# A change to a kernel

A Trainium2 kernel in Tile for eight cores. Each change is traced through the code before it is run; then its result is given, and at the end why.

## The inputs

From the reference program:

~~~python
kernel_name = 'mk_seq_postln_d2_jaxref_r8_84590e'
~~~

The reference program's inputs, by name, type and shape, before any split over the cores:

~~~text
L0_attn_x: bfloat16 [4, 1024, 128]
L0_attn_wq: bfloat16 [128, 1024]
L0_attn_wk_down: bfloat16 [128, 64]
L0_attn_wv_down: bfloat16 [128, 64]
L0_attn_wk_up: bfloat16 [32, 128]
L0_attn_wv_up: bfloat16 [32, 128]
L0_attn_wo: bfloat16 [1024, 128]
L0_ffn_rhs: bfloat16 [128, 128]
L1_attn_W_KQV: bfloat16 [384, 128]
L1_attn_W_O: bfloat16 [128, 128]
L1_ffn_W1: bfloat16 [512, 128]
L1_ffn_b1: bfloat16 [512]
L1_ffn_W2: bfloat16 [128, 512]
L1_ffn_b2: bfloat16 [128]
~~~

## The kernel

This version passes the check below. Parts that the changes do not touch are left out, as marked.

~~~python
import numpy as np
import concourse.bass as bass
import concourse.tile as tile
from concourse import mybir
from concourse.libnrt import (
    TRN2_NUM_CORES_PER_NODE,
    PhysicalAddress,
    get_dma_mask_from_physical,
    logical_to_physical_core_id,
)
BF = mybir.dt.bfloat16
F32 = mybir.dt.float32
ACTF = mybir.ActivationFunctionType
ALU = mybir.AluOpType
AX = mybir.AxisListType
ENG = mybir.EngineType
NODE = TRN2_NUM_CORES_PER_NODE
EPS = 1e-5
FC = 1
MAGIC = 12582912.0
GROUPS = [list(range(8))]
def input_shard_spec():
    return {}
def _phys_of(node_parity):
    return [logical_to_physical_core_id(lg, node_parity, trn_type="TRN2") for lg in range(NODE)]
def _bits(mask):
    return [e for e in range(16) if mask >> e & 1]
def _tables():
    import ml_dtypes
# ... lines 30 to 34 left out
    mask[0] = np.concatenate([np.tile(own, (1, 2)), np.tile(strict, (1, 2))], axis=0)
    mask[1] = np.concatenate([np.tile(own, (1, 2)), np.tile(own, (1, 2))], axis=0)
# ... lines 37 to 40 left out
    fr = np.tile(fr, (16, 1))
# ... lines 42 to 46 left out
    bsel = np.repeat(np.eye(4, dtype=np.float32)[:, :, None], 128, axis=2).astype(bf)
    return bsel, np.where(mask > 0, 0.0, -1e38).astype(bf), cs.astype(bf), qsel.astype(bf)
LAT = {
    ("PE", "DVE"): 200, ("PE", "ACT"): 200, ("PE", "POOL"): 200, ("DVE", "PE"): 178, ("ACT", "PE"): 176, ("POOL", "PE"): 170,
    ("ACT", "DVE"): 155, ("DVE", "ACT"): 170, ("DVE", "DVE"): 127, ("POOL", "DVE"): 75, ("DVE", "POOL"): 155,
    ("POOL", "POOL"): 100, ("PE", "PE"): 0, ("ACT", "ACT"): 0, ("POOL", "ACT"): 100, ("ACT", "POOL"): 155,
}
class Op:
    def __init__(self, eng, dur, fn, deps, acq, rel, ready, bias):
        self.eng, self.dur, self.fn, self.acq, self.rel, self.ready, self.bias = eng, dur, fn, acq, rel, ready, bias
        self.alts = None
        if isinstance(eng, dict):
            self.alts, self.eng = eng, next(iter(eng))
            self.dur = eng[self.eng]
        self.deps = [d if isinstance(d, tuple) else (d, None) for d in deps if d is not None]
        self.users = []
        self.rank = None
class Hold:
    def __init__(self, kind):
        self.kinds = (kind,) if isinstance(kind, str) else kind
        self.kind, self.slot, self.left = None, None, 0
class Planner:
    def __init__(self, slots):
        self.ops = []
        self.bias = 0
        self.slots = {k: list(range(n)) for k, n in slots.items()}
    def op(self, eng, dur, fn, *deps, acq=None, rel=None, ready=0):
        if eng == "PE" and dur not in (328, 263, 262, 150):
            dur = int(dur * 0.62)
        o = Op(eng, dur, fn, deps, acq, rel, ready, self.bias)
        if rel is not None:
            rel.left += 1
        for d, _ in o.deps:
            d.users.append(o)
        self.ops.append(o)
        return o
    def lat(self, d, o, extra):
        return LAT[(d.eng, o.eng)] if extra is None else extra
    def pick(self, hold):
        for n, k in enumerate(hold.kinds):
            if len(self.slots[k]) > n:
                return k
        return None
    def run(self):
        for o in reversed(self.ops):
# ... lines 92 to 98 left out
        waiting = {}
        for eng in ("PE", "DVE", "POOL", "ACT"):
            waiting[eng] = [o for o in self.ops if eng == o.eng or (o.alts and eng in o.alts)]
            free[eng] = 0
        for o in self.ops:
# ... lines 104 to 106 left out
        while left:
# ... lines 108 to 118 left out
            for eng, lst in waiting.items():
# ... lines 120 to 123 left out
                for o in lst:
                    if any(d.end is None for d, _ in o.deps):
                        continue
                    rt = max([o.ready] + [d.end + self.lat(d, o, e) for d, e in o.deps])
                    if rt > t:
                        nxt.append(rt)
                        continue
                    if o.acq is not None and self.pick(o.acq) is None:
                        continue
                    cand.append(o)
                if cand:
                    o = max(cand, key=lambda c: c.rank + c.bias)
                    for l in waiting.values():
                        if o in l:
                            l.remove(o)
                    if o.alts:
                        o.eng, o.dur = eng, o.alts[eng]
                    if o.acq is not None:
                        o.acq.kind = self.pick(o.acq)
                        o.acq.slot = self.slots[o.acq.kind].pop(0)
                    self.current = o.acq or o.rel
                    o.fn(eng) if o.alts else o.fn()
                    o.start, o.end = t, t + o.dur
                    free[eng] = o.end
# ... lines 148 to 155 left out
def kernel(tc: tile.TileContext, ins: dict, outs: list) -> None:
# ... lines 157 to 165 left out
    def pool(**kw):
        g = tc.tile_pool(**kw)
        pools.append(g)
        return g.__enter__()
    K = pool(name="konst", bufs=1)
    W = pool(name="work", bufs=4)
    PP = pool(name="probs", bufs=6)
    PS = pool(name="psum", bufs=1, space=bass.MemoryType.PSUM)
    s_tiles = [PS.tile([128, 2, 512], F32, tag=f"S{i}", name=f"S{i}") for i in range(3)]
    acc_t = PS.tile([128, 512], F32, tag="acc", name="acc")
    mt_t = PS.tile([128, 512], F32, tag="mt", name="mt")
    V, A, G, T = nc.vector, nc.scalar, nc.gpsimd, nc.tensor
    def as_bf(ap):
        return ap.bitcast(BF)
    def acopy(dst, src):
        A.activation(dst, src, ACTF.Copy)
    def mm(o, l, r, start=True, stop=True, skip=False):
        T.matmul(o, lhsT=l, rhs=r, start=start, stop=stop, skip_group_check=skip)
# ... lines 184 to 186 left out
    xk = K.tile([128, 8, 128], BF, name="xk")
    xv = x.rearrange("b (kb r two) d -> b two r kb d", two=2, r=64)
    ident = K.tile([128, 128], BF, name="ident")
    wq = K.tile([128, 1024], BF, name="wq")
    wku = K.tile([32, 128], BF, name="wku")
    wvu = K.tile([32, 128], BF, name="wvu")
    wkd = K.tile([128, 64], BF, name="wkd")
    wvd = K.tile([128, 64], BF, name="wvd")
    xres = K.tile([128, 4, 128], BF, name="xres")
    wo = K.tile([128, 8, 128], BF, name="wo")
    rhs = K.tile([128, 128], BF, name="rhs")
    wkqv = K.tile([128, 3, 128], BF, name="wkqv")
    wo1 = K.tile([128, 128], BF, name="wo1")
    w1 = K.tile([128, 4, 128], BF, name="w1")
    w2 = K.tile([128, 512], BF, name="w2")
    b1r = K.tile([4, 128], BF, name="b1r")
    bsel = K.tile([4, 4, 128], BF, name="bsel")
    b1T = K.tile([128, 4], F32, name="b1T")
    b2 = K.tile([1, 128], BF, name="b2")
    maskt = K.tile([128, 128], BF, name="maskt")
    csT = K.tile([128, 2, 2, 4, 128], BF, name="csT")
    qself = K.tile([128, 4], BF, name="qself")
    warm = K.tile([1, 2], F32, name="warm")
    V.memset(warm[:], 0.0)
    A.dma_start(out=wq[:], in_=ins["L0_attn_wq"][:, :])
    A.activation(warm[:, 0:1], warm[:, 1:2], ACTF.Exp)
    A.dma_start(out=wkd[:], in_=ins["L0_attn_wk_down"][:, :])
# ... lines 214 to 217 left out
    nc.sync.dma_start(out=xk[64:128, 2:8], in_=xv[bass.ds(bat_s, 1), bass.ds(1 - par_s, 1), :, 2:8, :])
    G.memset(ident[:], 1.0)
    G.affine_select(
        out=ident[:], in_=ident[:], pattern=[[1, 128]], compare_op=ALU.is_equal, fill=0.0, base=0, channel_multiplier=-1
    )
    G.dma_start(out=wku[:], in_=ins["L0_attn_wk_up"][:, :])
    G.dma_start(out=wvu[:], in_=ins["L0_attn_wv_up"][:, :])
    G.dma_start(out=rhs[:], in_=ins["L0_ffn_rhs"][:, :])
# ... lines 226 to 239 left out
    pd = [K.tile([128, 2, 2, 256], BF, name=f"pd{i}") for i in range(4)]
    v0 = K.tile([128, 8, 2, 33], BF, name="v0")
    v1 = K.tile([128, 8, 16, 9], BF, name="v1")
    neghalf = K.tile([128, 1], F32, name="neghalf")
    ones_f = K.tile([128, 128], F32, name="ones_f")
    ones_b = K.tile([1, 128], BF, name="ones_b")
    ones_c = K.tile([128, 1], BF, name="ones_c")
    x2T = K.tile([128, 4, 2, 128], BF, name="x2T")
    every = [K.tile([128, 8, 128 if c != FC else 130], BF, name=f"every{c}") for c in range(4)]
    recs = K.tile([128, 96], F32, name="recs")
    safe = K.tile([128, 2, 96], F32, name="safe")
    flagf = K.tile([1, 1], F32, name="flagf")
    flag = K.tile([1, 1], mybir.dt.int32, name="flag")
    for t in pd:
        G.memset(t[:, :, :, 0:64], 0.0)
    G.memset(v0[:, :, :, 32:33], 1.0)
    G.memset(neghalf[:], -0.5)
    G.memset(ones_f[:], 1.0)
    G.memset(ones_b[:], 1.0)
    G.memset(ones_c[:], 1.0)
    G.memset(v1[:, :, :, 8:9], 1.0)
    for t in every:
        V.memset(t[:], 0.0)
    P = Planner({"S": 3, "mt": 1})
    op = P.op
    def copy_op(n, dst, src, *deps, alts=("DVE", "ACT"), **kw):
        durs = {"DVE": 65 + n, "ACT": 52 + 0.833 * n}
        def f(eng):
            (V.tensor_copy if eng == "DVE" else acopy)(dst() if callable(dst) else dst, src())
        return op({e: int(durs[e]) for e in alts}, 0, f, *deps, **kw)
    def M():
        h = P.current
        return mt_t if h is None or h.kind == "mt" else s_tiles[h.slot][:, 0, :]
    def S(h):
        return s_tiles[h.slot]
    xT = K.tile([128, 8, 2, 64], BF, name="xT")
    wkuT = K.tile([128, 32], BF, name="wkuT")
    wqT = [K.tile([128, 4, 128], BF, name=f"wqT{i}") for i in range(2)]
    wqk = K.tile([128, 4, 2, 2, 32], BF, name="wqk")
    wkd4 = K.tile([128, 2, 2, 32], BF, name="wkd4")
    for dup in range(2):
        op("DVE", 85, lambda dup=dup: V.tensor_copy(wkd4[:, :, dup, :], wkd[:].rearrange("p (g l) -> p g l", g=2)), ready=3200)
    wkd_op = P.ops[-1]
    hq = Hold("S")
    def f():
        for h in range(8):
            T.transpose(as_bf(S(hq)[:, h // 4, 128 * (h % 4) // 2 : 128 * (h % 4) // 2 + 64]), wq[:, h * 128 : (h + 1) * 128], ident[:])
    o_wqT = op("PE", 856, f, acq=hq, ready=3150)
    hk = Hold("mt")
    o_kuT = op("PE", 107, lambda: T.transpose(as_bf(mt_t[:, 0:16]), wku[:], ident[0:32, 0:32]), acq=hk, ready=3300)
    c_kuT = op("DVE", 85, lambda: V.tensor_copy(wkuT[:], as_bf(mt_t[:, 0:16])), o_kuT, rel=hk)
    c_wq0 = op("DVE", 331, lambda: V.tensor_copy(wqT[0][:].rearrange("p a b -> p (a b)"), as_bf(S(hq)[:, 0, 0:256])), o_wqT, rel=hq)
    c_wq1 = op("ACT", 478, lambda: acopy(wqT[1][:].rearrange("p a b -> p (a b)"), as_bf(S(hq)[:, 1, 0:256])), o_wqT, rel=hq)
    hx0 = Hold("S")
    def f():
        for i in range(2):
            T.transpose(as_bf(S(hx0)[:, 0, 64 * i : 64 * i + 64]), xk[:, i, :], ident[:])
    o_x0 = op("PE", 214, f, acq=hx0, ready=4650)
    c_x0 = op("DVE", 198, lambda: V.tensor_copy(xT[:, 0:2].rearrange("p a h r -> p (a h r)"), as_bf(S(hx0)[:, 0, 0:128])), o_x0, rel=hx0)
    hqk = Hold("S")
    def f():
        for h in range(8):
            for i in range(2):
                mm(S(hqk)[:, i, 32 * h : 32 * h + 32], wqT[h // 4][:, h % 4, :], wkuT[:])
    o_qk = op("PE", 432, f, c_wq0, c_wq1, c_kuT, acq=hqk)
    def qk_src(i):
        return S(hqk)[:, i, 0:256].rearrange("p (g j l) -> p j g l", g=2, l=32)
    c_qk0 = op("DVE", 331, lambda: V.tensor_copy(wqk[:, :, :, 0, :], qk_src(0)), o_qk, rel=hqk)
    c_qk1 = op("ACT", 264, lambda: acopy(wqk[:, :, :, 1, :], qk_src(1)), o_qk, rel=hqk)
    hx1 = Hold("S")
    def f():
        for i in range(6):
            T.transpose(as_bf(S(hx1)[:, 0, 64 * i : 64 * i + 64]), xk[:, 2 + i, :], ident[:])
    o_x1 = op("PE", 642, f, acq=hx1, ready=6200)
    c_x1 = [
        copy_op(
            128, xT[:, 2 * c : 2 * c + 2].rearrange("p a h r -> p (a h r)"),
            lambda c=c: as_bf(S(hx1)[:, 0, 128 * (c - 1) : 128 * c]), o_x1, rel=hx1,
        )
        for c in range(1, 4)
    ]
    k0 = K.tile([128, 2, 1024], BF, name="k0")
    V.memset(k0[:], 0.0)
    q0 = K.tile([128, 4, 4, 128], BF, name="q0")
    K0, Q0, V0 = [None] * 4, [None] * 4, [None] * 4
    def proj0(c):
        xdep = [c_x0] if c == 0 else [c_x1[c - 1]]
        h1, h2 = Hold("mt" if c == 0 else "S"), Hold("S")
        def b1_():
            return mt_t if c == 0 else S(h1)[:, 0, :]
        def f():
            t = b1_()
            mm(t[:, 0:256], wkd4[:].rearrange("p g u l -> p (g u l)"), xT[:, 2 * c : 2 * c + 2].rearrange("p a h r -> p (a h r)"))
            for i in range(2):
                mm(t[:, 256 + 64 * i : 320 + 64 * i], xT[:, 2 * c + i].rearrange("p h r -> p (h r)"), wvd[:])
        o = op("PE", 320, f, *xdep, wkd_op, acq=h1, ready=4650)
        K0[c] = [
            copy_op(
                256, k0[64 * g : 64 * g + 32, g, c * 256 : (c + 1) * 256], lambda g=g: b1_()[64 * g : 64 * g + 32, 0:256], o, rel=h1
            )
            for g in range(2)
        ]
        V0[c] = copy_op(
            128, v0[:, 2 * c : 2 * c + 2, :, 0:32], lambda: b1_()[:, 256:384].rearrange("p (a g l) -> p a g l", a=2, g=2), o, rel=h1
        )
        def f():
            for j in range(4):
                mm(
                    S(h2)[:, j // 2, 128 * (j % 2) : 128 * (j % 2) + 128],
                    wqk[:, j].rearrange("p g u l -> p (g u l)"),
                    xT[:, 2 * c : 2 * c + 2, 0, :],
                )
        o = op("PE", 428, f, *xdep, c_qk0, c_qk1, acq=h2)
        Q0[c] = [
            copy_op(
                256, q0[:, c, 2 * j2 : 2 * j2 + 2].rearrange("p j r -> p (j r)"), lambda j2=j2: S(h2)[:, j2, 0:256], o, rel=h2
            )
            for j2 in range(2)
        ]
    for c in range(4):
        proj0(c)
    wvo = K.tile([128, 2, 128], BF, name="wvo")
    rhsq = K.tile([128, 128], BF, name="rhsq")
    rsc_b = K.tile([128, 128], F32, name="rsc_b")
    wvuT = K.tile([128, 32], BF, name="wvuT")
    rT = K.tile([128, 128], BF, name="rT")
    def vop(dur, fn, *deps, **kw):
        return op("DVE", dur, fn, *deps, **kw)
    def quantize_ops(src, dep, n, wd):
        am = W.tile([128, 1], F32, tag="am" + n, name="am")
        sc = W.tile([128, 1], F32, tag="sc" + n, name="sc")
        ri = W.tile([128, 1], F32, tag="ri" + n, name="ri")
        y = W.tile([128, 128], F32, tag="qy" + n, name="qy")
        q = W.tile([128, 128], BF, tag="qq" + n, name="qq")
        o = vop(202, lambda: V.tensor_reduce(am[:], src, axis=AX.X, op=ALU.max, apply_absolute_value=True), dep)
        o = osc = vop(69, lambda: V.tensor_scalar(sc[:], am[:], 1e-12, 1.0 / 127.0, op0=ALU.max, op1=ALU.mult), o)
        o = vop(75, lambda: V.reciprocal(ri[:], sc[:]), o)
        o = vop(196, lambda: V.tensor_scalar(y[:], src, ri[:, 0:1], MAGIC, op0=ALU.mult, op1=ALU.add), o)
        o = vop(135, lambda: V.tensor_scalar(y[:], y[:], MAGIC + 127.0, MAGIC - 127.0, op0=ALU.min, op1=ALU.max), o)
        o = op(
            {"DVE": 135, "POOL": 230}, 0,
            lambda eng: (V if eng == "DVE" else G).tensor_scalar(q[:], y[:], MAGIC, None, op0=ALU.subtract), o,
        )
        return o, osc, sc, q
    hA = Hold("S")
    def f():
        T.transpose(as_bf(S(hA)[:, 0, 0:16]), wvu[:], ident[0:32, 0:32])
        T.transpose(as_bf(S(hA)[:, 0, 64:128]), rhs[:], ident[:])
    o = op("PE", 134, f, acq=hA, ready=5900)
    c_vu = copy_op(32, wvuT[:], lambda: as_bf(S(hA)[:, 0, 0:16]), o, rel=hA)
    c_rT = copy_op(128, rT[:], lambda: as_bf(S(hA)[:, 0, 64:128]), o, rel=hA)
    o_rq, o_rsc, rsc, rq = quantize_ops(rT[:], c_rT, "r", 0)
    dg = K.tile([128, 128], F32, name="dg")
    o_dg = op("POOL", 400, lambda: G.tensor_scalar(dg[:], ident[:], rsc[:, 0:1], None, op0=ALU.mult), o_rsc)
    hB = Hold("S")
    def f():
        for g in range(2):
            for h in range(4):
                mm(S(hB)[32 * h : 32 * h + 32, 0, 128 * g : 128 * g + 128], wvuT[:], wo[:, 4 * g + h, :], skip=True)
    o = op("PE", 323, f, c_vu, acq=hB, ready=8000)
    c_wvo = copy_op(256, wvo[:].rearrange("p g d -> p (g d)"), lambda: S(hB)[:, 0, 0:256], o, rel=hB)
    hC = Hold("S")
    def f():
        T.transpose(as_bf(S(hC)[:, 0, 0:64]), rq[:], ident[:])
        mm(S(hC)[:, 0, 128:256], ones_f[:], dg[:])
    o = op("PE", 533, f, o_rq, o_dg, acq=hC)
    c_rq = copy_op(128, rhsq[:], lambda: as_bf(S(hC)[:, 0, 0:64]), o, rel=hC)
    c_rsc = copy_op(128, rsc_b[:], lambda: S(hC)[:, 0, 128:256], o, rel=hC)
    qsel_b = K.tile([128, 4, 128], BF, name="qsel_b")
    o_qs = op(
        "POOL", 900, lambda: G.tensor_copy(qsel_b[:], qself[:].unsqueeze(2).to_broadcast([128, 4, 128])), ready=9000
    )
    wT1 = K.tile([128, 5, 128], BF, name="wT1")
    wo1T = K.tile([128, 128], BF, name="wo1T")
    hD = Hold("S")
    def f():
        for i in range(4):
            T.transpose(as_bf(S(hD)[:, 0, 64 * i : 64 * i + 64]), wkqv[:, i, :] if i < 3 else wo1[:], ident[:])
    o = op("PE", 428, f, acq=hD, ready=9000)
    c_wT = copy_op(
        384, wT1[:, 0:5:2, :], lambda: as_bf(S(hD)[:, 0, 0:192]).rearrange("p (a b) -> p a b", b=128), o, rel=hD
    )
    c_wo1 = copy_op(128, wo1T[:], lambda: as_bf(S(hD)[:, 0, 192:256]), o, rel=hD)
    c_rot = None
    for i in range(2):
        d2 = wT1[:, 2 * i + 1, :].rearrange("p (a two) -> p a two", two=2)
        s2 = wT1[:, 2 * i, :].rearrange("p (a two) -> p a two", two=2)
        op("POOL", 332, lambda d2=d2, s2=s2: G.tensor_scalar(d2[:, :, 0], s2[:, :, 1], -1.0, None, op0=ALU.mult), c_wT)
        c_rot = op("POOL", 176, lambda d2=d2, s2=s2: G.tensor_copy(d2[:, :, 1], s2[:, :, 0]), c_wT, (c_rot, 0) if c_rot else None)
    w1T = K.tile([128, 4, 128], BF, name="w1T")
    w2T = K.tile([128, 4, 128], BF, name="w2T")
    c_ffw = {}
    def ternary(key, src, dst, rdy):
        n = key
        rs = K.tile([128, 1], F32, name="rs" + n)
        th = K.tile([128, 3], F32, name="th" + n)
        lo = K.tile([128, 512], BF, name="lo" + n)
        hi = K.tile([128, 512], BF, name="hi" + n)
        wt = K.tile([128, 512], BF, name="wt" + n)
        o = vop(602, lambda: V.tensor_reduce(rs[:], src, axis=AX.X, op=ALU.add, apply_absolute_value=True), ready=rdy)
        h = Hold(("mt", "S"))
        o = op("PE", 60, lambda: mm(M()[:, 0:1], ones_f[:], rs[:]), o, acq=h)
        o = vop(69, lambda: V.tensor_scalar(th[:, 0:1], M()[:, 0:1], 1.0 / 65536.0, 1e-8, op0=ALU.mult, op1=ALU.max), o, rel=h)
        o1 = vop(69, lambda: V.tensor_scalar(th[:, 1:2], th[:, 0:1], -0.5, None, op0=ALU.mult), o)
        o2 = vop(69, lambda: V.tensor_scalar(th[:, 2:3], th[:, 0:1], 0.5, None, op0=ALU.mult), o)
        o1 = vop(263, lambda: V.tensor_scalar(lo[:], src, th[:, 1:2], None, op0=ALU.is_lt), o1)
        o2 = vop(263, lambda: V.tensor_scalar(hi[:], src, th[:, 2:3], None, op0=ALU.is_gt), o2)
        o = vop(335, lambda: V.tensor_tensor(wt[:], hi[:], lo[:], op=ALU.subtract), o1, o2)
        h = Hold(("mt", "S"))
        def f():
            for i in range(4):
                T.transpose(as_bf(M()[:, 64 * i : 64 * i + 64]), wt[:, i * 128 : (i + 1) * 128], ident[:])
        o = op("PE", 428, f, o, acq=h)
        c_ffw[key] = vop(331, lambda: V.tensor_copy(dst[:].rearrange("p a b -> p (a b)"), as_bf(M()[:, 0:256])), o, rel=h)
    P.bias = 10000
    hb1 = Hold(("mt", "S"))
    o = op("PE", 60, lambda: T.transpose(as_bf(M()[:, 0:2]), b1r[:], ident[0:4, 0:4]), acq=hb1, ready=12500)
    c_b1 = op("DVE", 70, lambda: V.tensor_copy(b1T[:], as_bf(M()[:, 0:2])), o, rel=hb1)
    ternary("w1", w1[:].rearrange("p a b -> p (a b)"), w1T, 40000)
    ternary("w2", w2[:], w2T, 40000)
    P.bias = 0
    def layernorm_ops(src, dst, dep, n, psum=False, rel=None):
        st = W.tile([128, 6], F32, tag="st" + n, name="st")
        mv = W.tile([128, 2], F32, tag="mv" + n, name="mv")
        rs = W.tile([128, 1], F32, tag="rs" + n, name="rs")
        o = vop(202, lambda: V.bn_stats(st[:], src()), dep)
        o = vop(75, lambda: V.bn_aggr(mv[:], st[:]), o)
        def f():
            G.tensor_scalar(rs[:], mv[:, 1:2], EPS, None, op0=ALU.add)
            G.tensor_tensor(rs[:], rs[:], neghalf[:], op=ALU.pow)
        o = op("POOL", 790, f, o)
        return vop(
            319 if psum else 196,
            lambda: V.tensor_scalar(dst, src(), mv[:, 0:1], rs[:, 0:1], op0=ALU.subtract, op1=ALU.mult),
            o, rel=rel,
        )
    def copy_through_psum(pe_dur, pe_fn, deps, n, dst, src, bf=True):
        h = Hold(("mt", "S"))
        o = op("PE", pe_dur, pe_fn, *deps, acq=h)
        def f(eng):
            (V.tensor_copy if eng == "DVE" else acopy)(dst, src())
        return op({"DVE": int(65 + n * (0.52 if bf else 1.04)), "ACT": int(52 + 0.833 * n)}, 0, f, o, rel=h)
    def through_psum(pe_dur, pe_fn, deps, dve_dur, dve_fn, ready=0):
        h = Hold(("mt", "S"))
        o = op("PE", pe_dur, pe_fn, *deps, acq=h, ready=ready)
        return vop(dve_dur, dve_fn, o, rel=h)
    k1 = K.tile([128, 4, 8, 2, 64], BF, name="k1")
    o_k1z = [op("POOL", 900, lambda t=t: G.memset(k1[:, t], 0.0)) for t in range(4)]
    q1 = K.tile([128, 4, 4, 128], BF, name="q1")
    x2 = [K.tile([128, 128], BF, name=f"x2_{c}") for c in range(4)]
    x3b = [K.tile([128, 128], BF, name=f"x3b_{c}") for c in range(4)]
    x3T = K.tile([128, 4, 128], BF, name="x3T")
    yo = [K.tile([128, 128 if c != FC else 132], BF, name=f"yo{c}") for c in range(4)]
# ... lines 493 to 495 left out
    def arm_target(arm, r):
        ph = _phys_of(arm.node_id_4 & 1)[arm.logical - arm.logical % 8 + r]
        pa = PhysicalAddress.from_phys(ph)
        return pa, get_dma_mask_from_physical(arm.pa.phys, ph)
    def xchg_x2(c):
        for arm in tc.SwitchCoreId([ENG.Pool], n=n_arms):
            pa, mask = arm_target(arm, (arm.logical % 8) ^ 1)
            eng = _bits(mask)[:16]
            cc.remote_dma(
                x2T[:, c, 1, :], x2T[:, c, 0, :], remote_sem=cc.sems[c], pid=pa.pnc, routing_id=pa.rid,
                dma_engine_mask=sum(1 << e for e in eng),
            )
            cc.wait_inc(cc.sems[c], len(eng), acquire=[x2T[:, c, 1, :]])
    def yo_part(c, parity):
        return yo[c][:] if c != FC else yo[c][:, 2 * parity : 2 * parity + 130]
    def send_out(c):
        for arm in tc.SwitchCoreId([ENG.Pool], n=n_arms):
# ... lines 513 to 526 left out
        if c == 0:
            return
        if c == 1:
            store(0)
        store(c)
    def store(c):
        ov = out.rearrange("b (c r p) d -> c r b (p d)", c=4, p=2)
        ev = every[c][:].rearrange("q (b p) d -> q b (p d)", p=2)
        nc.sync.dma_start(out=ov[c], in_=ev if c != FC else ev[:, :, 2:258], cond=pid_s == 0)
    def tail0_math(on, dep, res, x2_dst):
        onf = on[:].rearrange("p h l -> p (h l)")
        oT = W.tile([128, 2, 128], BF, tag="oT", name="oT")
        r1 = W.tile([128, 128], F32, tag="r1", name="r1")
        x1 = W.tile([128, 128], F32, tag="x1", name="x1")
        qT = W.tile([128, 128], BF, tag="qT", name="qT")
        f0 = W.tile([128, 128], F32, tag="f0", name="f0")
        def f():
            for i in range(2):
                T.transpose(as_bf(M()[:, 64 * i : 64 * i + 64]), onf[:, i * 128 : (i + 1) * 128], ident[:])
        o = copy_through_psum(214, f, [dep], 256, oT[:].rearrange("p a b -> p (a b)"), lambda: as_bf(M()[:, 0:128]))
        def f():
            for i in range(2):
                mm(M()[:, 0:128], oT[:, i, :], wvo[:, i, :], start=i == 0, stop=i == 1)
# ... lines 550 to 552 left out
        o = copy_through_psum(
            107, lambda: T.transpose(as_bf(M()[:, 0:64]), q[:], ident[:]), [o], 128, qT[:], lambda: as_bf(M()[:, 0:64])
        )
        o = through_psum(
            107, lambda: mm(M()[:, 0:128], qT[:], rhsq[:]), [o, c_rq],
            263, lambda: V.scalar_tensor_tensor(f0[:], M()[:, 0:128], sc[:, 0:1], rsc_b[:], op0=ALU.mult, op1=ALU.mult),
        )
        o = vop(202, lambda: V.tensor_tensor(f0[:], f0[:], x1[:], op=ALU.add), o, c_rsc)
        return layernorm_ops(lambda: f0[:], x2_dst, o, "b")
    def tail0(c, on, dep):
        o = tail0_math(on, dep, xres[:, c, :], x2[c][:])
        o = copy_through_psum(
            107, lambda: T.transpose(as_bf(M()[:, 0:64]), x2[c][:], ident[:]), [o], 128, x2T[:, c, 0, :], lambda: as_bf(M()[:, 0:64])
        )
        ox = op("POOL", 300, lambda: xchg_x2(c), o)
        qa = W.tile([128, 128], BF, tag="qa", name="qa")
        qb = W.tile([128, 128], BF, tag="qb", name="qb")
        qs_ = W.tile([128, 128], BF, tag="qs", name="qs")
        h = Hold(("mt", "S"))
        def f():
            for i in range(2):
                mm(M()[:, i * 128 : (i + 1) * 128], wT1[:, 2 + i, :], x2T[:, c, 0, :])
        o = op("PE", 214, f, o, c_rot, acq=h)
        oa = vop(202, lambda: V.tensor_tensor(qa[:], M()[:, 0:128], csT[:, 0, 0, c, :], op=ALU.mult), o, rel=h)
        ob = vop(202, lambda: V.tensor_tensor(qb[:], M()[:, 128:256], csT[:, 0, 1, c, :], op=ALU.mult), o, rel=h)
        o = vop(135, lambda: V.tensor_tensor(qs_[:], qa[:], qb[:], op=ALU.add), oa, ob, o_qs)
        Q1[c] = [
            vop(
                335,
                lambda: V.tensor_tensor(
                    q1[:, c],
                    qs_[:].unsqueeze(1).to_broadcast([128, 4, 128]),
                    qsel_b[:],
                    op=ALU.mult,
                ),
                o,
            )
        ]
        ta = W.tile([128, 2, 128], BF, tag="ta", name="ta")
        tb = W.tile([128, 2, 128], BF, tag="tb", name="tb")
        hk = Hold(("mt", "S"))
        def f():
            for i in range(2):
                mm(M()[:, i * 256 : (i + 1) * 256], wT1[:, i, :], x2T[:, c].rearrange("p h r -> p (h r)"))
        o = op("PE", 427, f, (ox, 2000), c_rot, acq=hk)
        oa = vop(335, lambda: V.tensor_tensor(ta[:], M()[:, 0:256].rearrange("p (h r) -> p h r", h=2), csT[:, :, 0, c, :], op=ALU.mult), o, rel=hk)
        ob = vop(335, lambda: V.tensor_tensor(tb[:], M()[:, 256:512].rearrange("p (h r) -> p h r", h=2), csT[:, :, 1, c, :], op=ALU.mult), o, rel=hk)
        K1[c] = [
            op(
                {"DVE": 202, "POOL": 480},
                0,
                lambda eng, t=t: (V if eng == "DVE" else G).tensor_tensor(
                    k1[32 * t : 32 * t + 32, t, 2 * c : 2 * c + 2].rearrange("p k h r -> p h k r"),
                    ta[32 * t : 32 * t + 32].rearrange("p h (k r) -> p h k r", k=2),
# ... lines 607 to 613 left out
        def f():
            for i in range(2):
                for h_ in range(2):
                    mm(
                        M()[64 * h_ : 64 * h_ + 64, i * 128 : (i + 1) * 128],
                        x2T[:, c, h_, 64 * i : 64 * i + 64], wT1[:, 4, :], skip=True,
                    )
        V1[c] = copy_through_psum(
            428, f, [(ox, 2000), c_wT], 256, v1[:, 2 * c : 2 * c + 2, :, 0:8],
            lambda: M()[:, 0:256].rearrange("p (a h d) -> p a h d", a=2, h=16), bf=False,
        )
    def tail1a_math(on, dep, x2_, x3b_, x3T_):
        aT = W.tile([128, 128], BF, tag="aT", name="aT")
        r3 = W.tile([128, 128], F32, tag="r3", name="r3")
        o = through_psum(
            107, lambda: T.transpose(as_bf(M()[:, 0:64]), on[:].rearrange("p h d -> p (h d)"), ident[:]), [dep],
            131, lambda: V.tensor_copy(aT[:], as_bf(M()[:, 0:64])),
        )
# ... lines 632 to 635 left out
        o = layernorm_ops(lambda: r3[:], x3b_, o, "c")
        return through_psum(
            107, lambda: T.transpose(as_bf(M()[:, 0:64]), x3b_, ident[:]), [o],
            131, lambda: V.tensor_copy(x3T_, as_bf(M()[:, 0:64])),
        )
    def tail1a(c, on, dep):
        X3T[c] = tail1a_math(on, dep, x2[c][:], x3b[c][:], x3T[:, c, :])
    def tail1b_math(c, x3t_done, x3b_, x3T_, yo_, last_scores, last_exp):
        g = W.tile([128, 4, 128], BF, tag="g", name="g")
        if c < 3:
            h = Hold("S")
            h_ = lambda: S(h)[:, 0, :]
            t_ = lambda: S(h)[:, 1, 0:128]
            hold1, hold2 = {"acq": h}, {}
        else:
            h = Hold("mt")
            h_ = lambda: acc_t[:, :]
            t_ = lambda: mt_t[:, 0:128]
            hold1, hold2 = {}, {"acq": h}
        if c == 3:
            o0 = op(
                "PE", 427, lambda: mm(h_(), b1r[:], bsel[:].rearrange("p b r -> p (b r)"), stop=False, skip=True),
                state["norm"],
            )
        else:
            o0 = None
        def f():
            for b in range(4):
                mm(h_()[:, 128 * b : 128 * b + 128], w1T[:, b, :], x3T_, start=c < 3, skip=True)
        o1 = op("PE", 428, f, x3t_done, o0, c_ffw["w1"], (last_scores, 0) if last_scores else None, **hold1)
        def f():
            mm(t_(), ident[:], x3b_, stop=False)
            mm(t_(), ones_b[:], b2[:], start=False, stop=False)
        o2 = op("PE", 214, f, o1, **hold2)
        gs = []
        parts = ((0, 1, 2, 3),) if c < 3 else ((0, 1), (2, 3))
        for bs in parts:
            def f(bs=bs):
                if c == 3:
                    A.activation(
                        g[:, bs[0] : bs[-1] + 1, :].rearrange("p b r -> p (b r)"), h_()[:, 128 * bs[0] : 128 * bs[-1] + 128], ACTF.Gelu
                    )
                    return
                for b in bs:
                    A.activation(g[:, b, :], h_()[:, 128 * b : 128 * b + 128], ACTF.Gelu, bias=b1T[:, b : b + 1])
            gs.append(op("ACT", 265 if c == 3 else 1004 + (1283 if c == 0 else 0), f, o1, last_exp, c_b1))
        for bs, o in zip(parts, gs):
            def f(bs=bs):
                for b in bs:
                    mm(t_(), g[:, b, :], w2T[:, b, :], start=False, stop=b == 3)
            o = o2 = op("PE", 107 * len(bs), f, o, (o2, 0), c_ffw["w2"])
        return layernorm_ops(t_, yo_, o, "d", psum=True, rel=h)
    def tail1b(c, last_scores, last_exp):
        return tail1b_math(c, X3T[c], x3b[c][:], x3T[:, c, :], yo[c][:] if c != FC else yo[c][:, 2:130], last_scores, last_exp)
    pd_use, pf_use = [None] * 4, [None] * 6
    counts = {"pd": 0, "pf": 0}
    state = {"sc": None, "exp": None}
    def batch(layer, c, jobs, diag, acc):
        h = Hold("S")
        box = {}
        def f_sc(i):
            s = S(h)
            kT, heads, q, vs = jobs[i][:4]
            if diag:
                sv = s[:, i, 0:384].rearrange("p (u w) -> p u w", u=2)
                mm(sv[:, :, 0:128], ident[:], maskt[:].unsqueeze(1).to_broadcast([128, 2, 128]), stop=False, skip=True)
                for kb, lo, hi, o0, o1 in ((2 * c + 1, 64, 128, 0, 64), (2 * c, 0, 128, 64, 192)):
                    mm(sv[:, :, o0:o1], kT(kb), q[:, :, lo:hi], start=False, stop=kb == 2 * c, skip=True)
            else:
                mm(s[:, i, :].rearrange("p (u w) -> p u w", u=4), kT(jobs[i][4]), q)
        kdeps = [d for ds in (K0 if layer == 0 else K1)[: c + 1] for d in ds]
        qdeps = (Q0 if layer == 0 else Q1)[c]
        vdeps = (V0 if layer == 0 else V1)[: c + 1]
        o_sc = op(
            "PE", 328 if diag else 263, lambda: f_sc(0), *kdeps, *qdeps, (state["sc"], 0) if state["sc"] else None, acq=h
        )
        o_sc = op("PE", 328 if diag else 263, lambda: f_sc(1), (o_sc, 0))
        state["sc"] = o_sc
        scale = 128.0**-0.5 if layer == 0 else 8.0**-0.5
# ... lines 715 to 719 left out
            def f_exp():
                A.activation(p[:, :, :, 64:256], S(h)[:, :, 0:384].rearrange("p i (u w) -> p i u w", u=2), ACTF.Exp, scale=scale)
            o_exp = op("ACT", 691, f_exp, o_sc, (state["exp"], 0) if state["exp"] else None, prev, rel=h)
            o_p = o_exp
        else:
            n = counts["pf"]
            counts["pf"] += 1
            p = PP.tile([128, 2, 4, 128], BF, tag="pf", name="pf")
            prev = pf_use[n % 6]
            def f_exp():
                A.activation(p[:].rearrange("p i u w -> p i (u w)"), S(h)[:], ACTF.Exp, scale=scale)
# ... lines 731 to 745 left out
        acc["left"] += 4 * len(jobs) if not diag else 2 * sum(len(j[1]) for j in jobs)
        o_pv = op("PE", 262 if not diag else 150, f_pv, o_p, *vdeps, acc["after"])
        if diag:
            pd_use[n % 4] = o_pv
# ... lines 750 to 753 left out
    for layer in range(2):
        nh, l = ((8, 33), (16, 9))[layer]
        for c in range(4):
            ap = acc_t[:, 0 : nh * l].rearrange("p (h l) -> p h l", l=l)
            acc = {"ap": ap, "started": False, "left": 0, "after": prev_norm, "pvs": []}
            if layer == 0:
                kT = lambda g: (lambda kb: k0[:, g, kb * 128 : (kb + 1) * 128])
                vs = lambda h, kb: v0[:, kb, h // 4, :]
                for g in range(2):
                    batch(0, c, [
                        (kT(g), [4 * g + 2 * up, 4 * g + 2 * up + 1], q0[:, c, 2 * up : 2 * up + 2, :], vs) for up in range(2)
                    ], True, acc)
                for kp in range(c):
                    for g in range(2):
                        batch(0, c, [
                            (kT(g), range(4 * g, 4 * g + 4), q0[:, c, :, :], vs, 2 * kp + i)
                            for i in range(2)
                        ], False, acc)
# ... lines 772 to 787 left out
            on = W.tile([128, nh, l - 1], BF, tag=f"on{layer}", name="on")
            o = vop((115, 165)[layer], lambda ap=ap, rec=rec, l=l: V.reciprocal(rec, ap[:, :, l - 1 : l]), *acc["pvs"])
            prev_norm = vop(
                (335, 202)[layer],
                lambda ap=ap, rec=rec, on=on, l=l, nh=nh: V.tensor_tensor(
                    on[:], ap[:, :, 0 : l - 1], rec.to_broadcast([128, nh, l - 1]), op=ALU.mult
                ),
                o,
# ... lines 796 to 805 left out
    o = vop(120, lambda: V.tensor_scalar(safe[:, 0], recs[:], 2.0**-40, None, op0=ALU.is_ge), last_rec)
    o = vop(165, lambda: V.scalar_tensor_tensor(safe[:, 1], recs[:], 2.0**40, safe[:, 0], op0=ALU.is_le, op1=ALU.mult), o)
    o = vop(165, lambda: V.tensor_reduce(safe[:, 0, 0:1], safe[:, 1], axis=AX.X, op=ALU.min), o)
    o_safe = vop(
        69, lambda: V.tensor_scalar(yo[FC][:].rearrange("p (a f) -> p a f", f=2)[:, 0:66:65], safe[:, 0, 0:1].unsqueeze(1).to_broadcast([128, 2, 2]), -1.0, 1.0, op0=ALU.mult, op1=ALU.add), o
    )
    P.bias = 0
    for c in range(4):
        op("POOL", 550, lambda c=c: send_out(c), outs_[c], *([o_safe] if c == FC else []))
    with tc.collective(replica_groups=GROUPS, sems=8, shared_outs=[x2T[:, :, 1, :]] + [e[:] for e in every]) as cc:
        with tc.manual_schedule(engines={ENG.PE, ENG.Activation, ENG.DVE, ENG.Pool}):
            P.run()
    mm(mt_t[0:1, 0:8], ones_c[:], every[FC][:].rearrange("q (b p) d -> q b (p d)", p=2)[:, :, 0:260:259])
# ... lines 819 to 821 left out
    P.current = None
    def run_now(eng, dur, fn, *deps, acq=None, rel=None, ready=0):
        if acq is not None:
            acq.slot = 2
        fn("DVE") if isinstance(eng, dict) else fn()
    keypos = K.tile([128, 1024], F32, name="keypos")
    qpos = K.tile([128, 8], F32, name="qpos")
    neg = K.tile([128, 1024], F32, name="neg")
    sx = K.tile([128, 8, 128], BF, name="sx")
    sxT = K.tile([128, 1024], BF, name="sxT")
    sk0 = K.tile([32, 2, 1024], BF, name="sk0")
    sv0 = K.tile([128, 8, 64], BF, name="sv0")
    sq0 = K.tile([32, 8, 128], BF, name="sq0")
    sx2 = K.tile([128, 8, 128], BF, name="sx2")
    sx2T = K.tile([128, 1024], BF, name="sx2T")
    csn = K.tile([8, 2, 1024], BF, name="csn")
    sk1 = K.tile([8, 16, 1024], BF, name="sk1")
    sq1 = K.tile([8, 16, 128], BF, name="sq1")
    sv1 = K.tile([128, 8, 128], BF, name="sv1")
    sta = K.tile([8, 512], BF, name="sta")
    stb = K.tile([8, 512], BF, name="stb")
    ssc = K.tile([128, 1024], F32, name="ssc")
    spr = K.tile([128, 1024], BF, name="spr")
    spT = K.tile([128, 1024], BF, name="spT")
    smx = K.tile([128, 1], F32, name="smx")
    ssum = K.tile([128, 1], F32, name="ssum")
    son0 = K.tile([128, 8, 32], BF, name="son0")
    son1 = K.tile([128, 16, 8], BF, name="son1")
    sres = K.tile([128, 128], BF, name="sres")
    sx2c = K.tile([128, 128], BF, name="sx2c")
    sx3 = K.tile([128, 128], BF, name="sx3")
    sx3T = K.tile([128, 128], BF, name="sx3T")
    syo = K.tile([128, 128], BF, name="syo")
    def transposes(dst, src):
        for i in range(8):
            T.transpose(as_bf(s_tiles[2][:, 0, 64 * i : 64 * i + 64]), src(i), ident[:])
        V.tensor_copy(dst, as_bf(s_tiles[2][:, 0, :]))
    def softmax_head(n, q, k, v, scale, dst):
        st = s_tiles[n % 2]
        for i in range(2):
            mm(st[:, i, :], q, k(i))
        V.scalar_tensor_tensor(ssc[:], st[:].rearrange("p i w -> p (i w)"), scale, neg[:], op0=ALU.mult, op1=ALU.add)
        V.tensor_reduce(smx[:], ssc[:], axis=AX.X, op=ALU.max)
        V.tensor_scalar(smx[:], smx[:], -1.0, None, op0=ALU.mult)
        A.activation(spr[:], ssc[:], ACTF.Exp, bias=smx[:, 0:1])
        V.tensor_reduce(ssum[:], spr[:], axis=AX.X, op=ALU.add)
# ... lines 868 to 870 left out
        for i in range(8):
            mm(acc_t[:, 0:w], spT[:, i * 128 : (i + 1) * 128], v(i), start=i == 0, stop=i == 7)
        V.tensor_scalar(dst, acc_t[:, 0:w], ssum[:, 0:1], None, op0=ALU.mult)
    def causal(qt):
        V.tensor_scalar(neg[:], keypos[:], qpos[:, bass.ds(qt, 1)], -3e38, op0=ALU.is_gt, op1=ALU.mult)
    with tc.If(unsafe > 0, preferred_fallthrough_block=False):
        op = run_now
# ... lines 878 to 885 left out
        with tc.For_i(0, 4, 1) as b:
# ... lines 887 to 895 left out
            with tc.For_i(0, 8, 1) as qt:
                causal(qt)
                for h in range(8):
                    mm(mt_t[0:32, 0:128], wqk[:, h % 4, h // 4, 0, :], sxT[:, bass.ds(qt * 128, 128)])
                    V.tensor_copy(sq0[:, h, :], mt_t[0:32, 0:128])
                for h in range(8):
# ... lines 902 to 909 left out
            for h in range(16):
                for i in range(2):
                    for j in range(2):
                        mm(s_tiles[0][0:8, j, :], wT1[:, j, 8 * h : 8 * h + 8], sx2T[:, 512 * i : 512 * i + 512])
                    V.tensor_tensor(sta[:], s_tiles[0][0:8, 0, :], csn[:, 0, 512 * i : 512 * i + 512], op=ALU.mult)
                    V.tensor_tensor(stb[:], s_tiles[0][0:8, 1, :], csn[:, 1, 512 * i : 512 * i + 512], op=ALU.mult)
                    V.tensor_tensor(sk1[:, h, 512 * i : 512 * i + 512], sta[:], stb[:], op=ALU.add)
# ... lines 917 to 942 left out
~~~

## The check

Each version is built for the chip and then run in the instruction-level simulator with its race detector on. The run must end, and the outputs must be finite and agree with the reference within bounds. A version can fail by a data race, a semaphore race, a deadlock, NaN or inf, wrong values, a read of memory that it has not written, or a refusal by the build. The simulator fills memory that was never written with NaN and refuses most reads of bytes that still belong to an earlier tile. Tile gives a tile its slot at its first write; tiles of one tag take their slots in the order in which the code first writes them, while other ready work may be reordered; a deadlock over slots is found when the kernel is built.

## Change 1, to the kernel above

~~~diff
--- before.py
+++ after.py
@@ -283,13 +283,13 @@
     hq = Hold("S")
     def f():
         for h in range(8):
-            T.transpose(as_bf(S(hq)[:, h // 4, 128 * (h % 4) // 2 : 128 * (h % 4) // 2 + 64]), wq[:, h * 128 : (h + 1) * 128], ident[:])
+            T.transpose(as_bf((acc_t if h < 4 else S(hq)[:, 0, :])[:, 64 * (h % 4) : 64 * (h % 4) + 64]), wq[:, h * 128 : (h + 1) * 128], ident[:])
     o_wqT = op("PE", 856, f, acq=hq, ready=3150)
     hk = Hold("mt")
     o_kuT = op("PE", 107, lambda: T.transpose(as_bf(mt_t[:, 0:16]), wku[:], ident[0:32, 0:32]), acq=hk, ready=3300)
     c_kuT = op("DVE", 85, lambda: V.tensor_copy(wkuT[:], as_bf(mt_t[:, 0:16])), o_kuT, rel=hk)
-    c_wq0 = op("DVE", 331, lambda: V.tensor_copy(wqT[0][:].rearrange("p a b -> p (a b)"), as_bf(S(hq)[:, 0, 0:256])), o_wqT, rel=hq)
-    c_wq1 = op("ACT", 478, lambda: acopy(wqT[1][:].rearrange("p a b -> p (a b)"), as_bf(S(hq)[:, 1, 0:256])), o_wqT, rel=hq)
+    c_wq0 = op("DVE", 331, lambda: V.tensor_copy(wqT[0][:].rearrange("p a b -> p (a b)"), as_bf(acc_t[:, 0:256])), o_wqT)
+    c_wq1 = op("ACT", 478, lambda: acopy(wqT[1][:].rearrange("p a b -> p (a b)"), as_bf(S(hq)[:, 0, 0:256])), o_wqT, rel=hq)
     hx0 = Hold("S")
     def f():
         for i in range(2):
@@ -300,11 +300,11 @@
     def f():
         for h in range(8):
             for i in range(2):
-                mm(S(hqk)[:, i, 32 * h : 32 * h + 32], wqT[h // 4][:, h % 4, :], wkuT[:])
+                mm((acc_t if i == 0 else S(hqk)[:, 0, :])[:, 32 * h : 32 * h + 32], wqT[h // 4][:, h % 4, :], wkuT[:])
     o_qk = op("PE", 432, f, c_wq0, c_wq1, c_kuT, acq=hqk)
     def qk_src(i):
-        return S(hqk)[:, i, 0:256].rearrange("p (g j l) -> p j g l", g=2, l=32)
-    c_qk0 = op("DVE", 331, lambda: V.tensor_copy(wqk[:, :, :, 0, :], qk_src(0)), o_qk, rel=hqk)
+        return (acc_t if i == 0 else S(hqk)[:, 0, :])[:, 0:256].rearrange("p (g j l) -> p j g l", g=2, l=32)
+    c_qk0 = op("DVE", 331, lambda: V.tensor_copy(wqk[:, :, :, 0, :], qk_src(0)), o_qk)
     c_qk1 = op("ACT", 264, lambda: acopy(wqk[:, :, :, 1, :], qk_src(1)), o_qk, rel=hqk)
     hx1 = Hold("S")
     def f():
@@ -333,29 +333,47 @@
             for i in range(2):
                 mm(t[:, 256 + 64 * i : 320 + 64 * i], xT[:, 2 * c + i].rearrange("p h r -> p (h r)"), wvd[:])
         o = op("PE", 320, f, *xdep, wkd_op, acq=h1, ready=4650)
+        hk = Hold("S") if c == 0 else None
+        if c == 0:
+            o_k = op(
+                "PE", 213,
+                lambda: mm(S(hk)[:, 0, 0:256], wkd4[:].rearrange("p g u l -> p (g u l)"), xT[:, 0:2].rearrange("p a h r -> p (a h r)")),
+                *xdep, wkd_op, acq=hk, ready=4650,
+            )
         K0[c] = [
             copy_op(
-                256, k0[64 * g : 64 * g + 32, g, c * 256 : (c + 1) * 256], lambda g=g: b1_()[64 * g : 64 * g + 32, 0:256], o, rel=h1
+                256, k0[64 * g : 64 * g + 32, g, c * 256 : (c + 1) * 256],
+                lambda g=g: (b1_() if g == 0 or c else S(hk)[:, 0, :])[64 * g : 64 * g + 32, 0:256],
+                o_k if c == 0 and g else o, rel=hk if c == 0 and g else h1,
+                alts=("DVE", "ACT") if c else (("DVE", "ACT")[g],),
             )
             for g in range(2)
         ]
         V0[c] = copy_op(
             128, v0[:, 2 * c : 2 * c + 2, :, 0:32], lambda: b1_()[:, 256:384].rearrange("p (a g l) -> p a g l", a=2, g=2), o, rel=h1
         )
+        def q_bank(j2):
+            return acc_t if c == 0 and j2 == 0 else S(h2)[:, j2, :]
         def f():
             for j in range(4):
                 mm(
-                    S(h2)[:, j // 2, 128 * (j % 2) : 128 * (j % 2) + 128],
+                    q_bank(j // 2)[:, 128 * (j % 2) : 128 * (j % 2) + 128],
                     wqk[:, j].rearrange("p g u l -> p (g u l)"),
                     xT[:, 2 * c : 2 * c + 2, 0, :],
                 )
         o = op("PE", 428, f, *xdep, c_qk0, c_qk1, acq=h2)
-        Q0[c] = [
-            copy_op(
-                256, q0[:, c, 2 * j2 : 2 * j2 + 2].rearrange("p j r -> p (j r)"), lambda j2=j2: S(h2)[:, j2, 0:256], o, rel=h2
-            )
-            for j2 in range(2)
-        ]
+        if c == 0:
+            Q0[c] = [
+                copy_op(
+                    256, q0[:, c, 2 * j2 : 2 * j2 + 2].rearrange("p j r -> p (j r)"), lambda j2=j2: q_bank(j2)[:, 0:256], o,
+                    rel=h2 if j2 else None, alts=(("DVE", "ACT")[j2],),
+                )
+                for j2 in range(2)
+            ]
+        else:
+            Q0[c] = [
+                copy_op(512, q0[:, c].rearrange("p (a j) r -> p a (j r)", a=2), lambda: S(h2)[:, :, 0:256], o, rel=h2)
+            ]
     for c in range(4):
         proj0(c)
     wvo = K.tile([128, 2, 128], BF, name="wvo")
@@ -424,8 +442,8 @@
     for i in range(2):
         d2 = wT1[:, 2 * i + 1, :].rearrange("p (a two) -> p a two", two=2)
         s2 = wT1[:, 2 * i, :].rearrange("p (a two) -> p a two", two=2)
-        op("POOL", 332, lambda d2=d2, s2=s2: G.tensor_scalar(d2[:, :, 0], s2[:, :, 1], -1.0, None, op0=ALU.mult), c_wT)
-        c_rot = op("POOL", 176, lambda d2=d2, s2=s2: G.tensor_copy(d2[:, :, 1], s2[:, :, 0]), c_wT, (c_rot, 0) if c_rot else None)
+        o = op("POOL", 332, lambda d2=d2, s2=s2: G.tensor_scalar(d2[:, :, 0], s2[:, :, 1], -1.0, None, op0=ALU.mult), c_wT)
+        c_rot = op("POOL", 176, lambda d2=d2, s2=s2: G.tensor_copy(d2[:, :, 1], s2[:, :, 0]), (o, 0), (c_rot, 0) if c_rot else None)
     w1T = K.tile([128, 4, 128], BF, name="w1T")
     w2T = K.tile([128, 4, 128], BF, name="w2T")
     c_ffw = {}
~~~

### Trace

**Step 1. The diff, hunk by hunk.**
- Hunk 1: the `wq` transposes for h < 4 go to `acc_t[:, 0:256]`, and those for h ≥ 4 to `S(hq)[:, 0, 0:256]`. `c_wq0` reads `acc_t` and loses `rel=hq`; `c_wq1` reads bank 0 of the slot.
- Hunk 2: `o_qk` with i = 0 writes `acc_t`, and with i = 1 bank 0 of `S(hqk)`. `qk_src` follows; `c_qk0` loses its `rel`.
- Hunk 3, `proj0`: for c = 0 there is a new hold `hk` and a matmul `o_k` into `S(hk)[:, 0, 0:256]`. K0 for g = 1 reads it on ACT; g = 0 stays on `mt_t`, on DVE. Q0 for c = 0, j2 = 0 uses `acc_t`. Q0 for c > 0 becomes one copy of [128, 2, 256].
- Hunk 4: the POOL copy that makes `c_rot` now depends on the negation `(o, 0)` instead of on `c_wT`.

**Step 2. Slices and shapes in hunk 1.** For h = 0 the target is `acc_t[:, 0:64]`, for h = 3 `acc_t[:, 192:256]`, for h = 4 `S(hq)[:, 0, 0:64]`, for h = 7 columns 192:256. Each 64 fp32 columns, bitcast to bf16, hold 128 elements, which is one 128×128 transpose. `c_wq0` reads `as_bf(acc_t[:, 0:256])`, 512 bf16, into `wqT[0]` of 4×128 = 512. `c_wq1` reads 512 from the slot's bank 0. Heads 0 to 3 go to `wqT[0]`, heads 4 to 7 to `wqT[1]`, and `o_qk` uses `wqT[h // 4][:, h % 4, :]`. The mapping is intact.

**Step 3. Does anything order the uses of `acc_t`, which has no hold?** The chain is:
- `o_wqT` writes; `c_wq0` reads with dep `o_wqT`.
- `o_qk` writes with deps `c_wq0, c_wq1, c_kuT`.
- `c_qk0` reads with dep `o_qk`.
- the Q0 matmul for c = 0 writes with deps `*xdep, c_qk0, c_qk1`.
- `Q0[0][0]` reads with dep `o`.

The planner emits an op only when `any(d.end is None ...)` is false, so program order equals this chain. Tile then derives semaphores from the accesses, RAW and WAR alike. Each writer names the earlier reader, so none can be emitted early.

**Step 4. Can the first PV of attention overwrite `acc_t` before `Q0[0][0]` reads it?** For layer 0, c = 0, `acc["after"]` is `prev_norm`, whose initial value is in left-out lines. The order has another source: `o_pv = op("PE", ..., f_pv, o_p, *vdeps, acc["after"])`, with `o_p = o_exp` in the diagonal case, and `o_exp` depends on `o_sc`. `o_sc` takes `*qdeps`, that is `Q0[0]`, a list with both copies. Every c = 0 batch goes through this, so the PV follows the read. For c = 1 the `after` is the preceding norm, which itself follows the c = 0 PVs.

Later `acc_t` users in print (`tail1b_math` with c = 3, dep `state["norm"]`, and `softmax_head`) come far after.

**Step 5. Written-bits in the `acc_t` bank.** The new matmuls use `mm` with default `start=True, stop=True`. `o_qk` does eight 32-column pieces in the bank; each clears the bank's bits but not its data, and none accumulates, so earlier columns stay. The Q0 matmuls do two 128-column pieces the same way. They leave bits set on columns 0:256. The body of `f_pv` is left out; its `"started": False` belongs to an accumulator reused for c = 1, 2, 3, where the previous chunk's bits are equally set. The Trainium skill's PSUM page says a first matmul with the clearing flag clears the whole bank in the quadrants it writes, so stale bits from a finished group and stale bits from these matmuls are the same condition. No open group exists in `acc_t` when they run, by step 4.

**Step 6. Banks touched by two engines.** `c_wq0` on DVE reads `acc_t` while `c_wq1` on ACT reads a slot's bank 0: different banks. `c_qk0` and `c_qk1` likewise. For K0 at c = 0, DVE reads `mt_t` and ACT reads `S(hk)`. V0 may run on ACT against `mt_t` beside K0 g = 0 on DVE; Tile serializes a same-bank pair of two engines within a tensor, and all three copies could meet that way in the old code. The split lowers such meetings.

**Step 7. Hold counts.** `op` does `rel.left += 1` per releasing op.
- `hq`: 1 (`c_wq1`). `hqk`: 1 (`c_qk1`).
- `h1` at c = 0: K0 g = 0 and V0, 2; at c = 2: 3.
- new `hk`: K0 g = 1, 1.
- `h2` at c = 0: j2 = 1 only; at c = 3: the one copy.

Is a slot freed while something unlisted still reads it? At c = 0, `q_bank(0)` is `acc_t`, so `S(h2)` bank 0 is neither written nor read. For `hq` and `hqk` the non-releasing copy reads only `acc_t`. No reader is outside the count.

**Step 8. Could the extra S hold starve the planner?** Three S slots exist. `o_k` needs `c_x0` and `wkd_op`; its releaser depends only on `o_k`. `o_qk`'s releaser depends only on `o_qk`; the Q0 copies only on their matmul. No holder among these waits for another acquisition before its release, so each returns its slot.

**Step 9. Names and closures.** `hk` in `proj0` is local; the outer `hk` was consumed by `rel=hk` at `c_kuT`. The K0 lambda takes `S(hk)` only when `g == 0 or c` is false, i.e. c = 0, g = 1, where `hk` exists. The conditional `o_k if c == 0 and g else o` never touches `o_k` for c > 0. `o` is rebound to the Q0 matmul only after the K0 and V0 ops are made. The one-item `alts` gives dicts such as `{"ACT": ...}`, and `next(iter(eng))` handles them. With `rel=None` and no `acq`, `self.current` is None, but these functions never call `M()`.

**Step 10. Operands of the new instructions.** `o_k`: lhsT [128, 128], rhs [128, 256], output [128, 256] fp32, half a bank. K0 g = 1 reads partitions 64:96 and writes `k0[64:96, 1, 0:256]`, 256 columns each side; the rows carry g = 1, u = 0. The merged Q0 copy has source `S(h2)[:, :, 0:256]`, [128, 2, 256] across two banks, and destination `q0[:, c]` as `p a (j r)` with a = 2: j = 2a + j', matching `j // 2` and `j % 2`. The Trainium skill's advanced-details page states that one instruction may read several PSUM banks. `*qdeps` over a one-item list works.

**Step 11. Hunk 4.** `c_wT` is still reached through `o`, which depends on it. For i = 0, deps are `(o, 0)` and None (filtered); for i = 1, the new `o` and `(c_rot, 0)`. The two ops write disjoint columns of `d2`, both reading `s2`. The final `c_rot` now covers both negations, so the rotated-weight matmuls cannot be emitted ahead of one. This is stricter than before.

**Step 12. Weighing.** No fault was found. The riskiest new access is the unheld use of `acc_t` by the c = 0 query projection ahead of PV; `*qdeps` in `o_sc`, with `o_p` in `o_pv`, closes it. What is unseen is the `f_pv` body and the planner's release lines. The forecast is that the run ends with correct values.

Verdict before the run: it passes the check (chance of passing: 90 in 100).

### Result

The version passed the check.

## Why change 1 passed

A near version read memory that it had not written, or went out of bounds:

~~~text
concourse.bass_interp.WorkerFailure: Worker process crashed during simulation: 1 (exit code 1), 2 (exit code 1), 3 (exit code 1), 4 (exit code 1), 5 (exit code 1), 6 (exit code 1), 7 (exit code 1), 8 (exit code 1)
Worker 1 raised RuntimeError: Attempt to read data for sbuf tensor wT1_216 (id: 67) accessed memory that's partially uninitialized
(The other workers' errors are in this exception's `raised`, and on stderr.)
~~~

From that version to this one:

~~~diff
--- before.py
+++ after.py
@@ -443,6 +443,6 @@
         d2 = wT1[:, 2 * i + 1, :].rearrange("p (a two) -> p a two", two=2)
         s2 = wT1[:, 2 * i, :].rearrange("p (a two) -> p a two", two=2)
-        op("POOL", 332, lambda d2=d2, s2=s2: G.tensor_scalar(d2[:, :, 0], s2[:, :, 1], -1.0, None, op0=ALU.mult), c_wT)
-        c_rot = op("POOL", 176, lambda d2=d2, s2=s2: G.tensor_copy(d2[:, :, 1], s2[:, :, 0]), c_wT, (c_rot, 0) if c_rot else None)
+        o = op("POOL", 332, lambda d2=d2, s2=s2: G.tensor_scalar(d2[:, :, 0], s2[:, :, 1], -1.0, None, op0=ALU.mult), c_wT)
+        c_rot = op("POOL", 176, lambda d2=d2, s2=s2: G.tensor_copy(d2[:, :, 1], s2[:, :, 0]), (o, 0), (c_rot, 0) if c_rot else None)
     w1T = K.tile([128, 4, 128], BF, name="w1T")
     w2T = K.tile([128, 4, 128], BF, name="w2T")
~~~

Each rotated block of `wT1` has two POOL writers: `G.tensor_scalar` fills `d2[:, :, 0]` and `G.tensor_copy` fills `d2[:, :, 1]`. The matmuls that read `wT1[:, 2 + i, :]` and `wT1[:, i, :]` name only `c_rot`, the copy.

The deciding rule comes from the code. The planner skips an op only while `any(d.end is None for d, _ in o.deps)` or its time or slot is not ready, then picks the highest `c.rank + c.bias`. An op that no one names as a dependency can therefore be emitted after the reader of its bytes, and an access issued before the write cannot be made to wait for it.

In the near version the negation hung on `c_wT` and had no user. Its run reported `wT1_216` as "partially uninitialized", which fits even columns not yet written. Likely the reader is a rotated-weight matmul; the message names no instruction.

Here the copy depends on `(o, 0)`, and the second copy also on `(c_rot, 0)`, so the final `c_rot` follows both negations, and its readers follow all four writes. The starting kernel lacked this edge too; no printed dependency protected it, so its emission order alone did. The ranking lines are left out.

On a chip. No chip run of this version is shown, and a pass in the simulator leaves that open.

The trace in hindsight. Step 11 decided it: "The final `c_rot` now covers both negations". The near run confirms that this edge is needed. Step 12 placed the greatest risk at `acc_t`, but the near run shows an actual failure at `wT1`.

Step 5 is false where it says of the matmuls "They leave bits set on columns 0:256". Each has `start=True`, which clears the bank's bits, so after the last query-projection piece only columns 128:256 are set. The data of both pieces stays.

The passing run settles, for the simulator, the doubts on the `f_pv` body and the planner's release lines, which were left out.

To carry over. When a hand-written planner reorders ops by named dependencies, check that every writer of the bytes that a reader needs is reached from that reader's dependencies; a writer with no user is held in place by timing alone, which a change to nearby ops can shift.
